# A change to a kernel

A Trainium2 kernel in raw Bass. Each change is traced through the code before it is run; then its result is given, and at the end why.

## The inputs

From the reference program:

~~~python
kernel_name = 'mk_recurrent_d2_jaxref_r8_e2d2df'
~~~

The reference program's inputs, by name, type and shape:

~~~text
L0_attn_x: float32 [2, 2048, 128]
L0_attn_Wq: float32 [128, 128]
L0_attn_bq: float32 [128]
L0_attn_Wk: float32 [128, 128]
L0_attn_bk: float32 [128]
L0_attn_Wv: float32 [128, 128]
L0_attn_bv: float32 [128]
L0_attn_Wo: float32 [128, 128]
L0_attn_bo: float32 [128]
L0_attn_rw: float32 [16, 8, 64]
L0_ffn_Wg: float32 [128, 8]
L0_ffn_W1: float32 [8, 128, 256]
L0_ffn_b1: float32 [8, 256]
L0_ffn_W2: float32 [8, 256, 128]
L0_ffn_b2: float32 [8, 128]
L1_attn_rope_cos: float32 [508, 4]
L1_attn_rope_sin: float32 [508, 4]
L1_attn_wq: float32 [128, 128]
L1_attn_wk: float32 [128, 128]
L1_attn_wv: float32 [128, 128]
L1_attn_wo: float32 [128, 128]
L1_attn_q_norm_w: float32 [8]
L1_attn_k_norm_w: float32 [8]
L1_ffn_Wg: float32 [128, 8]
L1_ffn_bg: float32 [8]
L1_ffn_W1: float32 [8, 128, 512]
L1_ffn_W2: float32 [8, 512, 128]
~~~

## The kernel

This version passes the check below. Parts that the changes do not touch are left out, as marked.

~~~python
from contextlib import ExitStack
import concourse.bass as bass
from concourse import mybir
F32 = mybir.dt.float32
BF16 = mybir.dt.bfloat16
ALU = mybir.AluOpType
ACT = mybir.ActivationFunctionType
X_AXIS = mybir.AxisListType.X
P = 128
BATCH, SEQ, D = 2, 2048, 128
TOK = BATCH * SEQ
TILES = TOK // P
CHUNK = 512
CHUNKS = TOK // CHUNK
TPC = CHUNK // P
HEADS = 16
DK = D // HEADS
PAIRS = HEADS // 2
FEAT = 64
EXPERTS = 8
LN_EPS = 1e-5
EPS = 1e-6
PARTS = 3
# ... lines 24 to 29 stand in the diff
    pass
class Step:
    def __init__(self, turn, per_turn, number):
        self.turn, self.per_turn, self.number = turn, per_turn, number
    def __add__(self, n):
        return Step(self.turn, self.per_turn, self.number + n)
    def at(self, each, more):
        constant = self.number * each + more
        return constant if self.turn is None else self.turn * (self.per_turn * each) + constant
def bc(ap, shape):
# ... lines 40 to 46 stand in the diff
                for semaphore in taken:
                    pool.sem_clear(semaphore)
# ... lines 49 to 55 stand in the diff
    with ExitStack() as ctx:
        cleared = stage_semaphores(k, ctx, "consts_")("cleared")
        block = ctx.enter_context(nc.Block())
        @block.gpsimd
        def _(pool):
            pool.memset(k.ident[:, :], 0.0).then_inc(cleared, 1)
# ... lines 62 to 74 stand in the diff
            n += 2
            for part in range(PARTS):
                pool.affine_select(out=k.expert_rows[:, :, :], in_=k.expert_rows[:, :, :],
                                   compare_op=ALU.not_equal, fill=1.0, base=-EXPERTS * part,
                                   pattern=[[-1, EXPERTS], [0, P]], channel_multiplier=1).then_inc(cleared, 1)
                n += 1
                pool.wait_ge(cleared, n)
            for group in range(4):
                head = group % 2
                cols = k.sum_parity[:, 9 * head:9 * head + 9]
                pool.affine_select(out=cols, in_=cols, compare_op=ALU.not_equal, fill=1.0, base=-32 * group,
                                   pattern=[[-1, 9]], channel_multiplier=1).then_inc(cleared, 1)
                n += 1
                pool.wait_ge(cleared, n)
            pool.memset(k.pair_mask[0:FEAT, 0:DK], 1.0).then_inc(cleared, 1)
            pool.wait_ge(cleared, n + 1)
            pool.memset(k.pair_mask[FEAT:P, DK:2 * DK], 1.0).then_inc(cleared, 1)
# ... lines 92 to 104 stand in the diff
        summed, centred, squared, varred, rooted, scaled, normed, turned, evacuated = (
            sem(n) for n in ("summed", "centred", "squared", "varred", "rooted", "scaled", "normed",
                             "turned", "evacuated"))
        block = ctx.enter_context(nc.Block())
        if x_dram is not None:
            x_tiles = x_dram.rearrange("b (t p) d -> p (b t) d", p=P)
            @block.sync
            def _(sp):
                for g in range(GROUPS):
                    sp.dma_start(x[:, g * GT:(g + 1) * GT, :], x_tiles[:, g * GT:(g + 1) * GT, :]).then_inc(x_in[g], 16)
                k.load_weights(sp)
        def tiles(g):
            return slice(g * GT, (g + 1) * GT)
        @block.vector
        def _(dve):
            def centre(g):
                if x_dram is not None:
                    dve.wait_ge(x_in[g], 16)
                nc.vector.tensor_reduce(total[:, tiles(g)], x[:, tiles(g), :], X_AXIS, ALU.add).then_inc(summed, 1)
                dve.wait_ge(summed, 2 * g + 1)
                nc.vector.tensor_scalar(mean[:, tiles(g)], total[:, tiles(g)], 1.0 / D, None, ALU.mult).then_inc(summed, 1)
                dve.wait_ge(summed, 2 * g + 2)
                nc.vector.tensor_tensor(xc[:, tiles(g), :], x[:, tiles(g), :],
                                        bc(mean[:, tiles(g)].unsqueeze(2), [P, GT, D]), ALU.subtract).then_inc(centred, 1)
            def variance(g):
                dve.wait_ge(squared, g + 1)
                nc.vector.tensor_reduce(total[:, tiles(g)], sq[:, tiles(g), :], X_AXIS, ALU.add).then_inc(varred, 1)
                dve.wait_ge(varred, 2 * g + 1)
                nc.vector.tensor_scalar(var[:, tiles(g)], total[:, tiles(g)], 1.0 / D, LN_EPS, ALU.mult, ALU.add).then_inc(varred, 1)
                dve.wait_ge(rooted, g + 1)
                nc.vector.reciprocal(rstd[:, tiles(g)], root[:, tiles(g)]).then_inc(scaled, 1)
# ... lines 136 to 141 left out
        def _(pool):
            for g in range(GROUPS):
                pool.wait_ge(scaled, g + 1)
                nc.gpsimd.tensor_tensor(sq[:, tiles(g), :], xc[:, tiles(g), :],
                                        bc(rstd[:, tiles(g)].unsqueeze(2), [P, GT, D]), ALU.mult).then_inc(normed, 1)
        @block.scalar
        def _(act):
            def square(g):
                act.wait_ge(centred, g + 1)
                nc.scalar.activation(sq[:, tiles(g), :], xc[:, tiles(g), :], ACT.Square).then_inc(squared, 1)
            square(0)
            for g in range(GROUPS):
                if g + 1 < GROUPS:
                    square(g + 1)
                act.wait_ge(varred, 2 * g + 2)
                nc.scalar.activation(root[:, tiles(g)], var[:, tiles(g)], ACT.Sqrt).then_inc(rooted, 1)
            for c in range(CHUNKS):
                act.wait_ge(turned, c + 1)
                nc.scalar.activation(xnT[:, c * CHUNK:(c + 1) * CHUNK], bank[:, c % 8, :], ACT.Copy).then_inc(evacuated, 1)
        @block.tensor
        def _(pe):
            for c in range(CHUNKS):
                pe.wait_ge(normed, c // 2 + 1)
                for t in range(TPC):
                    mm = nc.tensor.transpose(bank[:, c % 8, t * P:(t + 1) * P], sq[:, c * TPC + t, :], k.ident[:, :])
                mm.then_inc(turned, 1)
def linear_attention(k, w, sT):
    nc = k.nc
    xnT, bank = k.xnT, k.bank
    FR = 8
    with ExitStack() as ctx:
        sem = stage_semaphores(k, ctx, "la_")
        sb = lambda name, shape: ctx.enter_context(nc.sbuf_tensor(f"la_{name}", shape, F32))
# ... lines 175 to 185 left out
            sem(n) for n in ("cleared", "q_ready", "k_ready", "v_ready", "q_out", "k_out", "v_out", "feat_ready",
                             "feat_out", "feat_used", "kv_out", "kvT_ready", "weights_out",
                             "den_step", "out_ready", "s_ready", "s_out"))
        block = ctx.enter_context(nc.Block())
        CB = CHUNKS // BATCH
        NF = 2 * TPC * CB
        Q_BANK, K_BANK, V_BANK, F_BANK, KV_BANK, T_BANK = 0, 1, 2, 3, 5, 7
        NUM_BANK, DEN_BANK, S_BANK = (0, 2), (1, 7), 5
# ... lines 194 to 196 left out
        def _(pool):
            pool.memset(v[:, :, :, :], 0.0).then_inc(cleared, 1)
            pool.wait_ge(cleared, 1)
            pool.memset(v[:, :, :, 2 * DK:2 * DK + 1], 1.0).then_inc(cleared, 1)
            pool.memset(num_w[:, :, :], 0.0).then_inc(cleared, 1)
            pool.memset(den_w[:, :, :], 0.0).then_inc(cleared, 1)
# ... lines 203 to 285 left out
        def _(act):
            k.wait_weights(act)
            for b in range(BATCH):
                for c in range(CB):
                    n = CB * b + c
                    act.wait_ge(q_ready, n + 1)
                    nc.scalar.activation(qT[:, n * CHUNK:(n + 1) * CHUNK], bank[:, Q_BANK, :], ACT.Identity,
                                         bias=w.bq[:, :]).then_inc(q_out, 1)
                    act.wait_ge(k_ready, n + 1)
                    nc.scalar.activation(kT[:, n * CHUNK:(n + 1) * CHUNK], bank[:, K_BANK, :], ACT.Identity,
                                         bias=w.bk[:, :]).then_inc(k_out, 1)
                act.wait_ge(feat_used, 2 * NF * b + NF)
                nc.scalar.activation(kvT[:, :, :], bank[:, KV_BANK:KV_BANK + 2, 0:P], ACT.Copy).then_inc(kv_out, 1)
                for c in range(CB):
                    n = CB * b + c
                    act.wait_ge(s_ready, n + 1)
                    nc.scalar.activation(sT[:, n * CHUNK:(n + 1) * CHUNK], bank[:, S_BANK + n % 2, :], ACT.Identity,
                                         bias=w.bo[:, :]).then_inc(s_out, 1)
        @block.vector
        def _(dve):
# ... lines 306 to 324 left out
            for b in range(BATCH):
# ... lines 326 to 335 left out
                turned = bank[:, T_BANK, 0:2 * P].rearrange("p (j e) -> p j e", e=32)
# ... lines 337 to 345 left out
def gates(k, tag, Wg, gT, gTf, bg=None, top=2):
    nc = k.nc
    bank, xnT = k.bank, k.xnT
    with ExitStack() as ctx:
        sem = stage_semaphores(k, ctx, f"{tag}_")
        sb = lambda name, shape, dt=F32: ctx.enter_context(nc.sbuf_tensor(f"{tag}_{name}", shape, dt))
        p = sb("probs", [P, TILES, EXPERTS])
        left = sb("left", [P, TILES, EXPERTS])
        hot = sb("hot", [P, TILES, EXPERTS])
        mask = sb("mask", [P, TILES, EXPERTS])
        one = sb("one", [P, TILES])
        col = sb("col", [P, EXPERTS])
        parts = sb("parts", [P, TILES, PARTS * EXPERTS], BF16)
        scored, stepped, exped, exp_ready, sum_ready, sum_done, gates_ready, turned, taken = (
            sem(n) for n in ("scored", "stepped", "exped", "exp_ready", "sum_ready", "sum_done", "gates_ready",
                             "turned", "taken"))
        block = ctx.enter_context(nc.Block())
        wide = [P, TILES, EXPERTS]
        LOGIT, SUM, TURN = 0, 1, 2
        per = 1024 // P
        @block.tensor
        def _(pe):
            k.wait_late(pe)
            for t in range(TILES):
                mm = nc.tensor.matmul(bank[:, LOGIT, t * EXPERTS:(t + 1) * EXPERTS], xnT[:, t * P:(t + 1) * P], Wg[:, :],
                                      start=True, stop=True)
            mm.then_inc(scored, 1)
            if top == 1:
                pe.wait_ge(sum_ready, 1)
                nc.tensor.matmul(bank[:, SUM, 0:EXPERTS], k.ones[:, :], col[:, :], start=True, stop=True).then_inc(sum_done, 1)
            pe.wait_ge(gates_ready, 1)
            for t in range(TILES):
                out = bank[:, TURN + t // per, :].bitcast(BF16)[0:PARTS * EXPERTS, (t % per) * P:(t % per + 1) * P]
                mm = nc.tensor.transpose(out, parts[:, t, :], k.identb[:, :])
                if t % per == per - 1:
                    mm.then_inc(turned, 1)
        @block.scalar
        def _(act):
            act.wait_ge(exp_ready, 1)
            nc.scalar.activation(p[:, :, :], left[:, :, :], ACT.Exp).then_inc(exped, 1)
            for n in range(TILES // per):
                act.wait_ge(turned, n + 1)
                src = bank[:, TURN + n, :].bitcast(BF16)[0:PARTS * EXPERTS, :]
                nc.scalar.activation(gT[:, n * per * P:(n + 1) * per * P], src, ACT.Copy).then_inc(taken, 1)
                if gTf is not None:
                    nc.scalar.activation(gTf[:, n * per * P:(n + 1) * per * P], src, ACT.Copy).then_inc(taken, 1)
        @block.vector
        def _(dve):
            n = 0
            def step(ins):
                nonlocal n
                ins.then_inc(stepped, 1)
                n += 1
                dve.wait_ge(stepped, n)
            tt, ts, red = nc.vector.tensor_tensor, nc.vector.tensor_scalar, nc.vector.tensor_reduce
            spread = lambda a: bc(a.unsqueeze(2), wide)
            k.wait_late(dve)
            dve.wait_ge(scored, 1)
# ... lines 404 to 408 left out
            tt(left[:, :, :], logits, spread(one[:, :]), ALU.subtract).then_inc(exp_ready, 1)
            dve.wait_ge(exped, 1)
# ... lines 411 to 427 left out
            if top == 1:
                red(col[:, :], p[:, :, :].rearrange("p t e -> p e t"), X_AXIS, ALU.add).then_inc(sum_ready, 1)
                dve.wait_ge(sum_done, 1)
                step(ts(col[:, :], bank[:, SUM, 0:EXPERTS], EPS, None, ALU.add))
                step(nc.vector.reciprocal(col[:, :], col[:, :]))
                step(tt(p[:, :, :], p[:, :, :], bc(col[:, :].unsqueeze(1), wide), ALU.mult))
                step(ts(p[:, :, :], p[:, :, :], float(TOK), None, ALU.mult))
            part = lambda i: parts[:, :, i * EXPERTS:(i + 1) * EXPERTS]
            step(nc.vector.tensor_copy(part(0), p[:, :, :]))
# ... lines 437 to 442 stand in the diff
    HB = hidden // P
    K = EXPERTS * HB
    R = 4
    with ExitStack() as ctx:
        sem = stage_semaphores(k, ctx, f"{tag}_")
        sb = lambda name, shape, dt=F32: ctx.enter_context(nc.sbuf_tensor(f"{tag}_{name}", shape, dt))
        gs = sb("gate", [P, 2, CHUNK])
        hs = sb("hidden", [P, R, CHUNK])
        hg = sb("gated", [P, R, CHUNK])
        g_ready, g_out, h_ready, h_out, hg_out, hg_used, y_out = (
            sem(n) for n in ("g_ready", "g_out", "h_ready", "h_out", "hg_out", "hg_used", "y_out"))
        block = ctx.enter_context(nc.Block())
        G_BANK, H_BANK, Y_BANK = (1, 2), (3, 4, 5, 7), 6
# ... lines 456 to 458 left out
        def _(pe):
            k.wait_late(pe)
            with pe.Fori(0, CHUNKS, 1) as i:
                x_in = xnT[:, bass.ds(i * CHUNK, CHUNK)]
                def second(n):
                    if n == 0:
                        pe.wait_ge(y_out, i + Y_FREE)
# ... lines 466 to 469 left out
                    mm = nc.tensor.matmul(bank[:, Y_BANK, :], W2[:, n, :], hg[:, n % R, :],
                                          start=(n == 0 and b2 is None), stop=(n == K - 1))
                    mm.then_inc(hg_used, 1)
                for n in range(K):
                    e, hb = n // HB, n % HB
                    if hb == 0:
                        pe.wait_ge(g_out, i * EXPERTS + (e - 1 + G_FREE))
                    pe.wait_ge(h_out, i * K + (n - R + 1 + H_FREE))
                    nc.tensor.matmul(bank[:, H_BANK[n % R], :], W1[:, n * P:(n + 1) * P], x_in,
                                     start=True, stop=True).then_inc(h_ready, 1)
# ... lines 480 to 487 left out
        def _(act):
            k.wait_late(act)
            act.sem_inc(g_out, G_FREE)
            act.sem_inc(h_out, H_FREE)
            act.sem_inc(y_out, Y_FREE)
            with act.Fori(0, CHUNKS, 1) as i:
                for n in range(K):
# ... lines 495 to 501 left out
                    if b1 is None:
                        ins = nc.scalar.activation(hs[:, n % R, :], bank[:, H_BANK[n % R], :], ACT.Relu)
                    else:
                        ins = nc.scalar.activation(hs[:, n % R, :], bank[:, H_BANK[n % R], :], ACT.Relu, bias=b1[:, n:n + 1])
# ... lines 506 to 509 left out
        def _(dve):
            dve.sem_inc(hg_out, HG_FREE)
            with dve.Fori(0, CHUNKS, 1) as i:
                for n in range(K):
                    e = n // HB
                    dve.wait_ge(g_out, i * EXPERTS + (e + 1 + G_FREE))
                    dve.wait_ge(h_out, i * K + (n + 1 + H_FREE))
                    dve.wait_ge(hg_used, i * K + (n - R + 1 + USED_FREE))
                    nc.vector.tensor_tensor(hg[:, n % R, :], hs[:, n % R, :], gs[:, e % 2, :], ALU.mult).then_inc(hg_out, 1)
        @block.gpsimd
        def _(pool):
            pool.sem_inc(hg_used, USED_FREE)
def add_gated(k, sT, gT):
    nc = k.nc
    bank = k.bank
    with ExitStack() as ctx:
        sem = stage_semaphores(k, ctx, "add_")
        product, turned, added = sem("product"), sem("turned"), sem("added")
        block = ctx.enter_context(nc.Block())
        @block.vector
        def _(dve):
            for c in range(CHUNKS + 1):
                if c < CHUNKS:
                    at = slice(c * CHUNK, (c + 1) * CHUNK)
                    nc.vector.tensor_tensor(sT[:, at], sT[:, at], gT[:, at], ALU.mult).then_inc(product, 1)
                if c:
                    dve.wait_ge(turned, c)
                    x = k.x[:, (c - 1) * TPC:c * TPC, :].rearrange("p t d -> p (t d)")
                    nc.vector.tensor_tensor(x, x, bank[:, (c - 1) % 8, :], ALU.add).then_inc(added, 1)
        @block.tensor
        def _(pe):
            for c in range(CHUNKS):
                pe.wait_ge(product, c + 1)
                for t in range(TPC):
                    at = (c * TPC + t) * P
                    mm = nc.tensor.transpose(bank[:, c % 8, t * P:(t + 1) * P], sT[:, at:at + P], k.ident[:, :])
                mm.then_inc(turned, 1)
# ... lines 547 to 551 left out
    bank, xnT = k.bank, k.xnT
    NG = SEQ // CHUNK
    with ExitStack() as ctx:
        sem = stage_semaphores(k, ctx, f"op{b}_")
        sb = lambda name, shape, dt=F32: ctx.enter_context(nc.sbuf_tensor(f"op{b}_{name}", shape, dt))
# ... lines 557 to 560 left out
        total, root, rstd = (st[:, i] for i in range(3))
# ... lines 562 to 564 left out
            sem(n) for n in ("cleared", "projected", "squared", "stat", "rooted", "scaled", "weighted", "roped",
                             "cast1", "left1", "cast2", "split_ready", "v_out", "turned", "taken_a", "taken_d"))
        block = ctx.enter_context(nc.Block())
        proj = bank[:, 0:TPC, :]
        qk_psum = [proj[:, :, i * D:(i + 1) * D].rearrange("p t (h e) -> p t h e", e=DK) for i in range(2)]
        flat = lambda t, i: t[:, i].rearrange("p t h e -> p (t h) e")
# ... lines 571 to 703 left out
def softmax_attention(k, b, QT, KT, V, attn):
    nc = k.nc
    bank = k.bank
# ... lines 707 to 710 left out
    R = 3
    PR = 8
    S_BANK, M_BANK, O_BANK, T_BANK = 0, 3, 6, 7
    AHEAD = 20
    SHIFTS_AFTER = 6
    with ExitStack() as ctx:
        sem = stage_semaphores(k, ctx, f"at{b}_")
        sb = lambda name, shape, dt=F32: ctx.enter_context(nc.sbuf_tensor(f"at{b}_{name}", shape, dt))
# ... lines 719 to 721 left out
        probs = sb("probs", [P, PR, CHUNK])
        tops = sb("tops", [P, 2, 2 * TPC, QC])
        neg = sb("neg", [P, 2 * TPC])
        left = sb("left", [P, 2, 2 * TPC])
# ... lines 726 to 730 left out
            sem(n) for n in ("cleared", "copy_allowed", "q_loaded", "k_loaded", "v_loaded", "m_ready", "m_out", "neg_ready",
                             "shift_step", "shift_ready", "shiftT_ready", "shift_in", "s_ready", "p_ready", "p_used",
                             "sums_out", "turned", "inv_ready", "attn_out", "pair_done"))
        block = ctx.enter_context(nc.Block())
# ... lines 735 to 737 left out
        ahead.turn = None
# ... lines 739 to 767 left out
            def load(pair, par):
                before_copy()
                chosen = lambda t, rows: t[rows, bass.ds(pair.at(1, 0), 1), :].rearrange("p a t -> p (a t)")
                nc.gpsimd.tensor_copy(queries[par][:, :], chosen(QT, slice(0, P))).then_inc(q_loaded, 1)
                pool.wait_ge(q_loaded, pair.at(1, 1))
                for h in range(2):
                    rows = slice(h * HEAD_ROWS, (h + 1) * HEAD_ROWS)
                    before_copy()
                    nc.gpsimd.tensor_copy(keys[par][h][rows, :], chosen(KT, rows)).then_inc(k_loaded, 1)
                    pool.wait_ge(k_loaded, pair.at(2, h + 1))
                before_copy()
                for h in range(2):
                    src = V[:, :, bass.ds(pair.at(2 * DK, h * DK), DK)]
                    nc.gpsimd.tensor_copy(values[par][:, :, h, 0:DK], src).then_inc(v_loaded, 1)
# ... lines 782 to 814 left out
        def _(pe):
# ... lines 816 to 858 left out
            def pair_steps(pair, chunk, par, final):
                for c in range(QC):
# ... lines 861 to 893 left out
                    for t in range(TPC):
                        mm = nc.tensor.matmul(bank[:, T_BANK, 256 + 18 * t:256 + 18 * (t + 1)], sumsT[:, t * P:(t + 1) * P],
# ... lines 896 to 903 left out
        def _(act):
            def take_shifts(m, par, c):
                act.wait_ge(shiftT_ready, m.at(1, 1))
                for h in range(2):
                    rows = slice(h * HEAD_ROWS + SHIFT, h * HEAD_ROWS + SHIFT + PARTS)
                    nc.scalar.activation(queries[par][rows, c * CHUNK:(c + 1) * CHUNK],
                                         bank[rows, T_BANK, 0:CHUNK // 2].bitcast(BF16), ACT.Copy).then_inc(shift_in, 1)
            def exponential(n, s):
# ... lines 912 to 914 left out
                nc.scalar.activation(probs[:, s % PR, :], bank[:, S_BANK + s % R, :], ACT.Exp).then_inc(p_ready, 1)
# ... lines 916 to 918 left out
            def pair_steps(pair, chunk, par, final):
                for c in range(QC):
# ... lines 921 to 929 left out
                    nc.scalar.activation(sumsT[:, :], bank[:, O_BANK, :], ACT.Copy).then_inc(sums_out, 1)
            turns(act, pair_steps)
        @block.vector
        def _(dve):
            TAKEN = AHEAD + G
            def maxima(m, of):
# ... lines 936 to 939 left out
                if of[-1] == S - 1:
# ... lines 941 to 943 left out
                    nc.vector.tensor_reduce(neg[:, :], tops[:, m.number % 2], X_AXIS, ALU.max, negate=True).then_inc(neg_ready, 1)
            maxima(Step(None, 0, 0), range(S))
            maxima(Step(None, 0, 1), range(TAKEN))
            def pair_steps(pair, chunk, par, final):
                for c in range(QC):
                    n = chunk + c
                    if not (final and c == QC - 1):
                        maxima(n + 1, range(TAKEN, S))
                    if not (final and c >= QC - 2):
                        maxima(two_on(n), range(TAKEN))
                    dve.wait_ge(turned, n.at(1, 1))
                    sums = bank[:, T_BANK, 256:256 + 18 * TPC].rearrange("p (t h e) -> p t h e", h=2, e=DK + 1)
                    nc.vector.reciprocal(inv[:, :].rearrange("p (t h) -> p t h", h=2), sums[:, :, :, DK]).then_inc(inv_ready, 1)
                    dve.wait_ge(inv_ready, n.at(1, 1))
                    to = attn[:, c * TPC:(c + 1) * TPC, bass.ds(pair.at(2 * DK, 0), 2 * DK)]
                    nc.vector.tensor_tensor(to.rearrange("p t (h e) -> p t h e", h=2), sums[:, :, :, 0:DK],
# ... lines 960 to 966 stand in the diff
    with ExitStack() as ctx:
        sem = stage_semaphores(k, ctx, f"fin{b}_")
# ... lines 969 to 1012 stand in the diff
                sp.wait_ge(added, c + 1)
                t0 = (b * NG + c) * TPC
                sp.dma_start(out_tiles[:, t0:t0 + TPC, :], k.x[:, t0:t0 + TPC, :]).then_inc(stored, 16)
            sp.wait_ge(stored, 16 * NG)
def build(nc, a, out):
    with ExitStack() as whole:
        def sb(ctx, name, shape, dt=F32):
            return ctx.enter_context(nc.sbuf_tensor(name, shape, dt))
        k, w = Core(), Core()
        k.nc = nc
        k.whole = whole
        k.bank = whole.enter_context(nc.psum_tensor("bank", [P, 8, CHUNK], F32))
        k.x = sb(whole, "x", [P, TILES, D])
        k.xnT = sb(whole, "xnT", [P, TOK])
        k.ident = sb(whole, "ident", [P, P])
        k.identb = sb(whole, "identb", [P, P], BF16)
        k.ones = sb(whole, "ones", [P, P])
        k.expert_rows = sb(whole, "expert_rows", [PARTS * EXPERTS, EXPERTS, P], BF16)
        k.sum_parity = sb(whole, "sum_parity", [P, 18])
        k.pair_mask = sb(whole, "pair_mask", [P, 2 * DK])
        k.weight_rank = sb(whole, "weight_rank", [P, EXPERTS])
        w.wqkv = sb(whole, "wqkv", [P, 3 * D])
        w.woT = sb(whole, "woT", [P, D])
        w.norm_w = sb(whole, "norm_w", [P, 2, DK])
        w.cos = sb(whole, "cos", [P, TPC, DK // 2])
        w.sin = sb(whole, "sin", [P, TPC, DK // 2])
        w.Wg1 = sb(whole, "Wg1", [P, EXPERTS])
# ... lines 1040 to 1046 stand in the diff
        W11 = sb(second, "W11", [P, EXPERTS * hidden1])
        W21 = sb(second, "W21", [P, n1, D])
        first = ExitStack()
        w.Wq, w.Wk, w.Wv = (sb(first, n, [P, D]) for n in ("Wq", "Wk", "Wv"))
        w.Wo = sb(first, "Wo", [P, 2, D])
        w.rw = sb(first, "rw", [P, HEADS * FEAT])
        w.bq, w.bk, w.bo = (sb(first, n, [P, 1]) for n in ("bq", "bk", "bo"))
        w.bv = sb(first, "bv", [P, D])
        Wg0 = sb(first, "Wg0", [P, EXPERTS])
        W10 = sb(first, "W10", [P, EXPERTS * hidden0])
        W20 = sb(first, "W20", [P, n0, D])
        b10 = sb(first, "b10", [P, n0])
        b20 = sb(first, "b20", [PARTS * EXPERTS, D])
        sT = sb(first, "sT", [P, TOK])
        column = lambda v: v.rearrange("(p o) -> p o", o=1)
        spread = lambda v: v.rearrange("(o n) -> o n", o=1).partition_broadcast(P)
# ... lines 1063 to 1068 left out
        late_loads = [(Wg0[:, :], a["L0_ffn_Wg"]),
                      (W10[:, :].rearrange("p (e h) -> p e h", e=EXPERTS), a["L0_ffn_W1"].rearrange("e d h -> d e h")),
                      (W20[:, :, :], a["L0_ffn_W2"].rearrange("e (b p) d -> p (e b) d", p=P)),
                      (b10[:, :], a["L0_ffn_b1T"])]
        late_loads += [(b20[EXPERTS * i:EXPERTS * (i + 1), :], a["L0_ffn_b2"]) for i in range(PARTS)]
        late_loads += [(w.Wg1[:, :], a["L1_ffn_Wg"]), (w.bg1[:, :], spread(a["L1_ffn_bg"])),
                       (w.wqkv[:, 0:D], a["L1_attn_wqT"]), (w.wqkv[:, D:2 * D], a["L1_attn_wkT"]),
                       (w.wqkv[:, 2 * D:3 * D], a["L1_attn_wvT"]), (w.woT[:, :], a["L1_attn_woT"]),
                       (w.norm_w[:, 0, :], spread(a["L1_attn_q_norm_w"])), (w.norm_w[:, 1, :], spread(a["L1_attn_k_norm_w"])),
# ... lines 1078 to 1089 stand in the diff
        k.wait_weights = lambda eng: eng.wait_ge(early, 16 * len(early_loads))
        k.wait_late = lambda eng: eng.wait_ge(late, 16 * len(late_loads))
        k.clear = [(w.rw[:, :], 0.0), (w.Wo[:, :, :], 0.0), (w.cos[:, :, :], 1.0), (w.sin[:, :, :], 0.0)]
        constants(k)
        normalise(k, "ln0", a["L0_attn_x"])
        linear_attention(k, w, sT)
        with ExitStack() as ctx:
# ... lines 1097 to 1110 stand in the diff
                QT = sb(ctx, f"QT{b}", [P, PAIRS, SEQ], BF16)
                KT = sb(ctx, f"KT{b}", [P, PAIRS, SEQ], BF16)
                V = sb(ctx, f"V{b}", [P, SEQ // P, D])
# ... lines 1114 to 1120 stand in the diff
    import concourse.bacc as _bacc
    from concourse import mybir as _mybir
    from concourse.bass_utils import run_bass_kernel_spmd as _run
    nc = _bacc.Bacc("TRN2", target_bir_lowering=False, num_devices=1)
    arrays, args = {}, {}
    for name, a in inputs.items():
        a = _np.asarray(a)
        if name in _TURNED:
            name, a = _TURNED[name], a.T
# ... lines 1130 to 1134 left out
    out = nc.dram_tensor("out_dram", (BATCH, SEQ, D), F32, kind="ExternalOutput").ap()
# ... lines 1136 to 1138 left out
~~~

## The check

Each version is built for the chip and then run in the instruction-level simulator with its race detector on. The run must end, and the outputs must be finite and agree with the reference within bounds. A version can fail by a data race, a semaphore race, a deadlock, NaN or inf, wrong values, a read of memory that it has not written, or a refusal by the build. The simulator fills memory that was never written with NaN and refuses most reads of bytes that still belong to an earlier tile.

## Change 1, to the kernel above

~~~diff
--- before.py
+++ after.py
@@ -24,6 +24,8 @@
 GROUPS = 4
 GT = TILES // GROUPS
 ROPE = 508
+SLOT_TILES = TILES + EXPERTS - 1
+SLOTS = SLOT_TILES * P
 HEAD_ROWS = 64
 SHIFT = 32
 class Core:
@@ -40,7 +42,9 @@
     return ap.to_broadcast(shape)
 def stage_semaphores(k, ctx, stage):
     nc, taken = k.nc, []
-    def clear():
+    def clear(failed, *_):
+        if failed:
+            return
         with nc.Block() as block:
             @block.gpsimd
             def _(pool):
@@ -49,7 +53,7 @@
     def sem(name):
         taken.append(ctx.enter_context(nc.semaphore(stage + name)))
         return taken[-1]
-    ctx.callback(clear)
+    ctx.push(clear)
     return sem
 def constants(k):
     nc = k.nc
@@ -62,13 +66,19 @@
             pool.memset(k.identb[:, :], 0.0).then_inc(cleared, 1)
             pool.memset(k.expert_rows[:, :, :], 0.0).then_inc(cleared, 1)
             pool.memset(k.ones[:, :], 1.0)
+            pool.memset(k.before[:, :], 1.0).then_inc(cleared, 1)
+            pool.memset(k.zeros[:, :], 0.0).then_inc(k.zeros_ready, 1)
+            pool.iota(k.number[:, :], [[1, SLOT_TILES]], base=0, channel_multiplier=0, allow_small_or_imprecise_dtypes=True)
+            pool.iota(k.tile_start[:, :], [[P, TILES]], base=0, channel_multiplier=0, allow_small_or_imprecise_dtypes=True)
             for ap, value in k.clear:
                 pool.memset(ap, value)
             pool.memset(k.sum_parity[:, :], 0.0).then_inc(cleared, 1)
             pool.memset(k.pair_mask[:, :], 0.0).then_inc(cleared, 1)
             pool.memset(k.weight_rank[:, :], 0.0).then_inc(cleared, 1)
-            n = 6
+            n = 7
             pool.wait_ge(cleared, n)
+            pool.affine_select(out=k.before[:, :], in_=k.before[:, :], compare_op=ALU.is_ge, fill=0.0, base=-1,
+                               pattern=[[1, P]], channel_multiplier=-1)
             for m in (k.ident, k.identb):
                 pool.affine_select(out=m[:, :], in_=m[:, :], compare_op=ALU.not_equal, fill=1.0, base=0,
                                    pattern=[[-1, P]], channel_multiplier=1).then_inc(cleared, 1)
@@ -92,13 +102,13 @@
             pool.wait_ge(cleared, n + 2)
             for e in range(EXPERTS):
                 pool.memset(k.weight_rank[:, e:e + 1], float(EXPERTS - e))
-def normalise(k, tag, x_dram=None):
+def normalise(k, tag, x_dram=None, rows=None):
     nc = k.nc
     x, xnT, bank = k.x, k.xnT, k.bank
     with ExitStack() as ctx:
         sem = stage_semaphores(k, ctx, f"{tag}_")
         xc = ctx.enter_context(nc.sbuf_tensor(f"{tag}_centred", [P, TILES, D], F32))
-        sq = ctx.enter_context(nc.sbuf_tensor(f"{tag}_squares", [P, TILES, D], F32))
+        sq = rows if rows is not None else ctx.enter_context(nc.sbuf_tensor(f"{tag}_squares", [P, TILES, D], F32))
         st = ctx.enter_context(nc.sbuf_tensor(f"{tag}_stats", [P, 5, TILES], F32))
         total, mean, var, root, rstd = (st[:, i, :] for i in range(5))
         x_in = [sem(f"x_in{g}") for g in range(GROUPS)]
@@ -437,6 +447,227 @@
             step(tt(left[:, :, :], p[:, :, :], part(0), ALU.subtract))
             step(nc.vector.tensor_copy(part(1), left[:, :, :]))
             tt(part(2), left[:, :, :], part(1), ALU.subtract).then_inc(gates_ready, 1)
+def route(k, tag, Wg, bg, rows, r, sorted_dram):
+    nc = k.nc
+    bank, xnT = k.bank, k.xnT
+    with ExitStack() as ctx:
+        sem = stage_semaphores(k, ctx, f"{tag}_")
+        sb = lambda name, shape, dt=F32: ctx.enter_context(nc.sbuf_tensor(f"{tag}_{name}", shape, dt))
+        p = sb("probs", [P, TILES, EXPERTS])
+        left = sb("left", [P, TILES, EXPERTS])
+        hot = sb("hot", [P, TILES, EXPERTS])
+        counts = [sb(f"counts{i}", [P, TILES, EXPERTS]) for i in range(2)]
+        over = sb("over", [P, EXPERTS, TILES])
+        upto = sb("upto", [P, EXPERTS, EXPERTS])
+        tiles = sb("tiles", [P, 3, EXPERTS])
+        past = sb("past", [P, SLOT_TILES, EXPERTS])
+        at = sb("at", [P, SLOT_TILES])
+        one = sb("one", [P, TILES])
+        col = sb("col", [P, EXPERTS])
+        scored, stepped, exped, exp_ready, sum_ready, sum_done, hot_ready, counted, slot_ready, scattered = (
+            sem(n) for n in ("scored", "stepped", "exped", "exp_ready", "sum_ready", "sum_done", "hot_ready",
+                             "counted", "slot_ready", "scattered"))
+        block = ctx.enter_context(nc.Block())
+        wide = [P, TILES, EXPERTS]
+        LOGIT, SUM, WITHIN, TOTAL = 0, 1, 2, 3
+        NW = TILES * EXPERTS
+        @block.tensor
+        def _(pe):
+            for t in range(TILES):
+                mm = nc.tensor.matmul(bank[:, LOGIT, t * EXPERTS:(t + 1) * EXPERTS], xnT[:, t * P:(t + 1) * P], Wg[:, :],
+                                      start=True, stop=True)
+            mm.then_inc(scored, 1)
+            pe.wait_ge(hot_ready, 1)
+            flat = hot[:, :, :].rearrange("p t e -> p (t e)")
+            nc.tensor.matmul(bank[:, WITHIN, 0:NW], k.before[:, :], flat, start=True, stop=True)
+            nc.tensor.matmul(bank[:, TOTAL, 0:NW], k.ones[:, :], flat, start=True, stop=True).then_inc(counted, 1)
+            pe.wait_ge(sum_ready, 1)
+            nc.tensor.matmul(bank[:, SUM, 0:EXPERTS], k.ones[:, :], col[:, :], start=True, stop=True).then_inc(sum_done, 1)
+        @block.scalar
+        def _(act):
+            act.wait_ge(exp_ready, 1)
+            nc.scalar.activation(p[:, :, :], left[:, :, :], ACT.Exp).then_inc(exped, 1)
+        @block.gpsimd
+        def _(pool):
+            pool.wait_ge(k.zeros_stored, 16 * 8)
+            pool.wait_ge(slot_ready, 1)
+            for t in range(TILES):
+                pool.indirect_dma_start(sorted_dram, bass.IndirectOffsetOnAxis(ap=r.slot[:, t:t + 1], axis=0),
+                                        rows[:, t, :], None).then_inc(scattered, 16)
+            pool.wait_ge(scattered, 16 * TILES)
+        @block.vector
+        def _(dve):
+            n = 0
+            def step(ins):
+                nonlocal n
+                ins.then_inc(stepped, 1)
+                n += 1
+                dve.wait_ge(stepped, n)
+            tt, ts, red, cp = nc.vector.tensor_tensor, nc.vector.tensor_scalar, nc.vector.tensor_reduce, nc.vector.tensor_copy
+            spread = lambda a: bc(a.unsqueeze(2), wide)
+            in_bank = lambda i: bank[:, i, 0:NW].rearrange("p (t e) -> p t e", e=EXPERTS)
+            number = k.number[:, 0:EXPERTS]
+            tt(upto[:, :, :], bc(number.unsqueeze(2), [P, EXPERTS, EXPERTS]), bc(number.unsqueeze(1), [P, EXPERTS, EXPERTS]), ALU.is_ge)
+            dve.wait_ge(scored, 1)
+            step(tt(p[:, :, :], in_bank(LOGIT), bc(bg[:, :].unsqueeze(1), wide), ALU.add))
+            step(red(one[:, :], p[:, :, :], X_AXIS, ALU.max))
+            tt(left[:, :, :], p[:, :, :], spread(one[:, :]), ALU.subtract).then_inc(exp_ready, 1)
+            dve.wait_ge(exped, 1)
+            step(red(one[:, :], p[:, :, :], X_AXIS, ALU.add))
+            step(nc.vector.reciprocal(one[:, :], one[:, :]))
+            step(tt(p[:, :, :], p[:, :, :], spread(one[:, :]), ALU.mult))
+            step(red(one[:, :], p[:, :, :], X_AXIS, ALU.max))
+            step(tt(hot[:, :, :], p[:, :, :], spread(one[:, :]), ALU.is_equal))
+            step(tt(hot[:, :, :], hot[:, :, :], bc(k.weight_rank[:, :].unsqueeze(1), wide), ALU.mult))
+            step(red(one[:, :], hot[:, :, :], X_AXIS, ALU.max))
+            tt(hot[:, :, :], hot[:, :, :], spread(one[:, :]), ALU.is_equal).then_inc(hot_ready, 1)
+            dve.wait_ge(counted, 1)
+            step(cp(counts[0][:, :, :], in_bank(TOTAL)))
+            i, d = 0, 1
+            while d < TILES:
+                cp(counts[1 - i][:, 0:d, :], counts[i][:, 0:d, :])
+                step(tt(counts[1 - i][:, d:TILES, :], counts[i][:, d:TILES, :], counts[i][:, 0:TILES - d, :], ALU.add))
+                i, d = 1 - i, 2 * d
+            total = counts[i][:, TILES - 1, :]
+            mine, end, start = (tiles[:, j, :] for j in range(3))
+            step(tt(over[:, :, :], bc(total.unsqueeze(2), [P, EXPERTS, TILES]), bc(k.tile_start[:, :].unsqueeze(1), [P, EXPERTS, TILES]), ALU.is_gt))
+            step(red(mine, over[:, :, :], X_AXIS, ALU.add))
+            step(tt(upto[:, :, :], upto[:, :, :], bc(mine.unsqueeze(1), [P, EXPERTS, EXPERTS]), ALU.mult))
+            step(red(end, upto[:, :, :], X_AXIS, ALU.add))
+            step(tt(start, end, mine, ALU.subtract))
+            step(ts(start, start, float(P), None, ALU.mult))
+            step(tt(left[:, :, :], counts[i][:, :, :], bc(start.unsqueeze(1), wide), ALU.add))
+            step(tt(left[:, :, :], left[:, :, :], in_bank(TOTAL), ALU.subtract))
+            step(tt(left[:, :, :], left[:, :, :], in_bank(WITHIN), ALU.add))
+            step(tt(left[:, :, :], left[:, :, :], hot[:, :, :], ALU.mult))
+            step(red(one[:, :], left[:, :, :], X_AXIS, ALU.add))
+            cp(r.slot[:, :], one[:, :]).then_inc(slot_ready, 1)
+            step(tt(past[:, :, :], bc(k.number[:, :].unsqueeze(2), [P, SLOT_TILES, EXPERTS]), bc(end.unsqueeze(1), [P, SLOT_TILES, EXPERTS]), ALU.is_ge))
+            step(red(at[:, :], past[:, :, :], X_AXIS, ALU.add))
+            step(ts(at[:, :], at[:, :], float(EXPERTS - 1), float(r.hidden), ALU.min, ALU.mult))
+            cp(r.weight_at[:, :], at[:, :])
+            step(tt(p[:, :, :], p[:, :, :], hot[:, :, :], ALU.mult))
+            red(col[:, :], p[:, :, :].rearrange("p t e -> p e t"), X_AXIS, ALU.add).then_inc(sum_ready, 1)
+            dve.wait_ge(sum_done, 1)
+            step(ts(col[:, :], bank[:, SUM, 0:EXPERTS], EPS, None, ALU.add))
+            step(nc.vector.reciprocal(col[:, :], col[:, :]))
+            step(tt(p[:, :, :], p[:, :, :], bc(col[:, :].unsqueeze(1), wide), ALU.mult))
+            step(ts(p[:, :, :], p[:, :, :], float(TOK), None, ALU.mult))
+            red(r.gate[:, :], p[:, :, :], X_AXIS, ALU.add)
+def sorted_experts(k, tag, W1, W2, r, rows, sorted_dram, made_dram):
+    nc = k.nc
+    bank = k.bank
+    HB = r.hidden // P
+    GROUP_OF = 13
+    NG = SLOT_TILES // GROUP_OF
+    assert NG * GROUP_OF == SLOT_TILES
+    with ExitStack() as ctx:
+        sem = stage_semaphores(k, ctx, f"{tag}_")
+        sb = lambda name, shape, dt=F32: ctx.enter_context(nc.sbuf_tensor(f"{tag}_{name}", shape, dt))
+        slots = sb("slots", [P, SLOT_TILES, D])
+        slotsT = sb("slotsT", [P, SLOTS])
+        xT = sb("xT", [P, P])
+        h = sb("h", [P, r.hidden])
+        hT = sb("hT", [P, r.hidden])
+        x_in = [sem(f"x_in{g}") for g in range(NG)]
+        gathered = [sem(f"gathered{g}") for g in range(GROUPS)]
+        (x_turned, xT_out, x_ready, h_ready, h_out, h_turned, hT_out, y_ready, y_out, y_stored,
+         scaled) = (sem(n) for n in ("x_turned", "xT_out", "x_ready", "h_ready", "h_out", "h_turned", "hT_out", "y_ready",
+                                     "y_out", "y_stored", "scaled"))
+        x_allowed = sem("x_allowed")
+        block = ctx.enter_context(nc.Block())
+        H_BANK, HT_BANK, Y_BANK = 0, 1, 2
+        NT = -(-SLOT_TILES // TPC)
+        T_BANKS = 4
+        dram_tiles = lambda d, g: d[g * GROUP_OF * P:(g + 1) * GROUP_OF * P, :].rearrange("(j p) d -> p j d", p=P)
+        group = lambda g: slots[:, g * GROUP_OF:(g + 1) * GROUP_OF, :]
+        in_bank = lambda n: min(TPC, SLOT_TILES - n * TPC)
+        @block.sync
+        def _(sp):
+            for g in range(NG):
+                sp.dma_start(group(g), dram_tiles(sorted_dram, g)).then_inc(x_in[g], 16)
+            for g in range(NG):
+                sp.wait_ge(y_out, (g + 1) * GROUP_OF)
+                sp.dma_start(dram_tiles(made_dram, g), group(g)).then_inc(y_stored, 16)
+        @block.tensor
+        def _(pe):
+            for n in range(NT):
+                if n >= T_BANKS:
+                    pe.wait_ge(xT_out, n - T_BANKS + 1)
+                pe.wait_ge(x_in[min(n * TPC + in_bank(n) - 1, SLOT_TILES - 1) // GROUP_OF], 16)
+                for i in range(in_bank(n)):
+                    mm = nc.tensor.transpose(bank[:, 3 + n % T_BANKS, i * P:(i + 1) * P], slots[:, n * TPC + i, :], k.ident[:, :])
+                mm.then_inc(x_turned, 1)
+            def hidden(j, at):
+                pe.wait_ge(x_ready, j + 1)
+                nc.tensor.matmul(bank[:, H_BANK, 0:r.hidden], xT[:, :], W1[:, bass.ds(at, r.hidden)], start=True, stop=True).then_inc(h_ready, 1)
+            def turn(j):
+                pe.wait_ge(h_out, j + 1)
+                for i in range(HB):
+                    mm = nc.tensor.transpose(bank[:, HT_BANK, i * P:(i + 1) * P], h[:, i * P:(i + 1) * P], k.ident[:, :])
+                mm.then_inc(h_turned, 1)
+            def made(j, at):
+                pe.wait_ge(hT_out, j + 1)
+                for i in range(HB):
+                    mm = nc.tensor.matmul(bank[:, Y_BANK, 0:D], hT[:, i * P:(i + 1) * P], W2[:, bass.ds(at + i * P, D)],
+                                          start=(i == 0), stop=(i == HB - 1))
+                mm.then_inc(y_ready, 1)
+            load = lambda j: pe.value_load(r.weight_at[0:1, j], min_val=0, max_val=(EXPERTS - 1) * r.hidden)
+            hidden(0, load(slice(0, 1)))
+            turn(0)
+            with pe.Fori(0, SLOT_TILES - 1, 1) as i:
+                now, before = load(bass.ds(i + 1, 1)), load(bass.ds(i, 1))
+                hidden(i + 1, now)
+                pe.wait_ge(y_out, i)
+                made(i, before)
+                turn(i + 1)
+            pe.wait_ge(y_out, SLOT_TILES - 1)
+            made(SLOT_TILES - 1, load(slice(SLOT_TILES - 1, SLOT_TILES)))
+        @block.gpsimd
+        def _(pool):
+            pool.wait_ge(xT_out, NT)
+            nc.gpsimd.tensor_copy(xT[:, :], slotsT[:, 0:P]).then_inc(x_ready, 1)
+            with pool.Fori(0, SLOT_TILES - 1, 1) as i:
+                pool.wait_ge(h_ready, i + 1)
+                pool.sem_inc(x_allowed, 1)
+                nc.gpsimd.tensor_copy(xT[:, :], slotsT[:, bass.ds(i * P + P, P)]).then_inc(x_ready, 1)
+            pool.wait_ge(y_stored, 16 * NG)
+            for t in range(TILES):
+                pool.indirect_dma_start(rows[:, t, :], None, made_dram,
+                                        bass.IndirectOffsetOnAxis(ap=r.slot[:, t:t + 1], axis=0)).then_inc(gathered[t // GT], 16)
+        @block.scalar
+        def _(act):
+            for n in range(0, NT, 2):
+                act.wait_ge(x_turned, n + 1)
+                nc.scalar.activation(slotsT[:, n * CHUNK:n * CHUNK + in_bank(n) * P], bank[:, 3 + n % T_BANKS, 0:in_bank(n) * P],
+                                     ACT.Copy).then_inc(xT_out, 1)
+                if n + 1 < NT:
+                    act.wait_ge(x_turned, n + 2)
+                    nc.scalar.activation(slotsT[:, (n + 1) * CHUNK:(n + 1) * CHUNK + in_bank(n + 1) * P],
+                                         bank[:, 3 + (n + 1) % T_BANKS, 0:in_bank(n + 1) * P], ACT.Copy).then_inc(xT_out, 1)
+            def relu(j):
+                act.wait_ge(h_ready, j + 1)
+                nc.scalar.activation(h[:, :], bank[:, H_BANK, 0:r.hidden], ACT.Relu).then_inc(h_out, 1)
+            def keep(j, to):
+                act.wait_ge(y_ready, j + 1)
+                nc.scalar.activation(to.rearrange("p a d -> p (a d)"), bank[:, Y_BANK, 0:D], ACT.Copy).then_inc(y_out, 1)
+            relu(0)
+            with act.Fori(0, SLOT_TILES - 1, 1) as i:
+                relu(i + 1)
+                keep(i, slots[:, bass.ds(i, 1), :])
+            keep(SLOT_TILES - 1, slots[:, SLOT_TILES - 1:SLOT_TILES, :])
+            for g in range(GROUPS):
+                act.wait_ge(scaled, g + 1)
+                nc.scalar.activation(rows[:, g * GT:(g + 1) * GT, :], rows[:, g * GT:(g + 1) * GT, :], ACT.Silu)
+        @block.vector
+        def _(dve):
+            with dve.Fori(0, SLOT_TILES, 1) as i:
+                dve.wait_ge(h_turned, i + 1)
+                nc.vector.tensor_copy(hT[:, :], bank[:, HT_BANK, 0:r.hidden]).then_inc(hT_out, 1)
+            for g in range(GROUPS):
+                dve.wait_ge(gathered[g], 16 * GT)
+                part = rows[:, g * GT:(g + 1) * GT, :]
+                nc.vector.tensor_tensor(part, part, bc(r.gate[:, g * GT:(g + 1) * GT].unsqueeze(2), [P, GT, D]), ALU.mult).then_inc(scaled, 1)
 def experts(k, tag, W1, W2, gT, hidden, out, b1=None, b2=None, gTf=None):
     nc = k.nc
     bank, xnT = k.bank, k.xnT
@@ -960,7 +1191,7 @@
                                             bc(inv[:, :].rearrange("p (t h) -> p t h", h=2).unsqueeze(3), [P, TPC, 2, DK]),
                                             ALU.mult).then_inc(attn_out, 1)
             turns(dve, pair_steps)
-def finish(k, b, w, attn, gT, out_dram):
+def finish(k, b, w, attn, g_rows, out_dram):
     nc = k.nc
     bank = k.bank
     NG = SEQ // CHUNK
@@ -969,44 +1200,38 @@
         sb = lambda name, shape: ctx.enter_context(nc.sbuf_tensor(f"fin{b}_{name}", shape, F32))
         attnT = sb("attnT", [P, NG, CHUNK])
         product = sb("product", [P, NG, CHUNK])
-        turned, taken, projected, gated, back, added, stored = (
-            sem(n) for n in ("turned", "taken", "projected", "gated", "back", "added", "stored"))
+        turned, taken, projected, gated, added, stored = (
+            sem(n) for n in ("turned", "taken", "projected", "gated", "added", "stored"))
         block = ctx.enter_context(nc.Block())
         out_tiles = out_dram.rearrange("b (t p) d -> p (b t) d", p=P)
         @block.tensor
         def _(pe):
-            for c in range(NG + 2):
+            for c in range(NG + 1):
                 if c < NG:
                     for t in range(TPC):
-                        mm = nc.tensor.transpose(bank[:, c % 2, t * P:(t + 1) * P], attn[:, c * TPC + t, :], k.ident[:, :])
-                        if c >= 2 and t == 0:
-                            pass
+                        mm = nc.tensor.transpose(bank[:, c, t * P:(t + 1) * P], attn[:, c * TPC + t, :], k.ident[:, :])
                     mm.then_inc(turned, 1)
-                if 0 <= c - 1 < NG:
+                if c:
                     pe.wait_ge(taken, c)
-                    nc.tensor.matmul(bank[:, 2 + (c - 1) % 2, :], w.woT[:, :], attnT[:, c - 1, :], start=True, stop=True).then_inc(projected, 1)
-                if c >= 2:
-                    pe.wait_ge(gated, c - 1)
                     for t in range(TPC):
-                        mm = nc.tensor.transpose(bank[:, 4 + (c - 2), t * P:(t + 1) * P], product[:, c - 2, t * P:(t + 1) * P], k.ident[:, :])
-                    mm.then_inc(back, 1)
+                        mm = nc.tensor.matmul(bank[:, NG + c - 1, t * P:(t + 1) * P], attnT[:, c - 1, t * P:(t + 1) * P], w.woT[:, :],
+                                              start=True, stop=True)
+                    mm.then_inc(projected, 1)
         @block.scalar
         def _(act):
             for c in range(NG):
                 act.wait_ge(turned, c + 1)
-                nc.scalar.activation(attnT[:, c, :], bank[:, c % 2, :], ACT.Copy).then_inc(taken, 1)
+                nc.scalar.activation(attnT[:, c, :], bank[:, c, :], ACT.Copy).then_inc(taken, 1)
         @block.vector
         def _(dve):
-            for c in range(NG + 1):
-                if c < NG:
-                    dve.wait_ge(projected, c + 1)
-                    at = SEQ * b + c * CHUNK
-                    nc.vector.tensor_tensor(product[:, c, :], bank[:, 2 + c % 2, :], gT[:, at:at + CHUNK], ALU.mult).then_inc(gated, 1)
-                if c:
-                    dve.wait_ge(back, c)
-                    t0 = (b * NG + c - 1) * TPC
-                    x = k.x[:, t0:t0 + TPC, :].rearrange("p t d -> p (t d)")
-                    nc.vector.tensor_tensor(x, x, bank[:, 4 + (c - 1), :], ALU.add).then_inc(added, 1)
+            def flat(a, c):
+                t0 = (b * NG + c) * TPC
+                return a[:, t0:t0 + TPC, :].rearrange("p t d -> p (t d)")
+            for c in range(NG):
+                dve.wait_ge(projected, c + 1)
+                nc.vector.tensor_tensor(product[:, c, :], bank[:, NG + c, :], flat(g_rows, c), ALU.mult).then_inc(gated, 1)
+                dve.wait_ge(gated, c + 1)
+                nc.vector.tensor_tensor(flat(k.x, c), flat(k.x, c), product[:, c, :], ALU.add).then_inc(added, 1)
         @block.sync
         def _(sp):
             for c in range(NG):
@@ -1040,7 +1265,21 @@
         w.bg1 = sb(whole, "bg1", [P, EXPERTS])
         early = whole.enter_context(nc.semaphore("early_weights_in"))
         late = whole.enter_context(nc.semaphore("late_weights_in"))
-        g1T = sb(whole, "g1T", [P, TOK])
+        g_rows = sb(whole, "g_rows", [P, TILES, D])
+        g0T = g_rows[:, :, :].rearrange("p t d -> p (t d)")
+        k.before = sb(whole, "before", [P, P])
+        k.zeros = sb(whole, "zeros", [P, SLOTS * D // P // 8])
+        k.number = sb(whole, "number", [P, SLOT_TILES])
+        k.tile_start = sb(whole, "tile_start", [P, TILES])
+        k.zeros_ready = whole.enter_context(nc.semaphore("zeros_ready"))
+        k.zeros_stored = whole.enter_context(nc.semaphore("zeros_stored"))
+        sorted_dram = nc.dram_tensor("sorted_tokens", (SLOTS, D), F32).ap()
+        made_dram = nc.dram_tensor("made_of_sorted", (SLOTS, D), F32).ap()
+        r = Core()
+        r.hidden = a["L1_ffn_W1"].shape[2]
+        r.gate = sb(whole, "gate1", [P, TILES])
+        r.slot = sb(whole, "slot", [P, TILES], mybir.dt.uint32)
+        r.weight_at = sb(whole, "weight_at", [P, SLOT_TILES], mybir.dt.int32)
         hidden0, hidden1 = a["L0_ffn_W1"].shape[2], a["L1_ffn_W1"].shape[2]
         n0, n1 = EXPERTS * hidden0 // P, EXPERTS * hidden1 // P
         second = ExitStack()
@@ -1078,12 +1317,16 @@
                        (W11[:, :].rearrange("p (e h) -> p e h", e=EXPERTS), a["L1_ffn_W1"].rearrange("e d h -> d e h")),
                        (W21[:, :, :], a["L1_ffn_W2"].rearrange("e (b p) d -> p (e b) d", p=P))]
         lead = TPC * P - ROPE
-        for r, name in ((w.cos, "L1_attn_rope_cos"), (w.sin, "L1_attn_rope_sin")):
-            late_loads += [(r[lead:P, 0, :], a[name][0:P - lead, :]),
-                           (r[:, 1:TPC, :], a[name][P - lead:ROPE, :].rearrange("(t p) f -> p t f", p=P))]
+        for table, name in ((w.cos, "L1_attn_rope_cos"), (w.sin, "L1_attn_rope_sin")):
+            late_loads += [(table[lead:P, 0, :], a[name][0:P - lead, :]),
+                           (table[:, 1:TPC, :], a[name][P - lead:ROPE, :].rearrange("(t p) f -> p t f", p=P))]
         def load_weights(sp):
             for to, of in early_loads:
                 sp.dma_start(to, of).then_inc(early, 16)
+            sp.wait_ge(k.zeros_ready, 1)
+            zero_rows = sorted_dram.rearrange("a d -> (a d)").rearrange("(i p f) -> i p f", i=8, p=P)
+            for i in range(8):
+                sp.dma_start(zero_rows[i], k.zeros[:, :]).then_inc(k.zeros_stored, 16)
             for to, of in late_loads:
                 sp.dma_start(to, of).then_inc(late, 16)
         k.load_weights = load_weights
@@ -1097,14 +1340,12 @@
             gT = sb(ctx, "g0_parts", [PARTS * EXPERTS, TOK], BF16)
             gTf = sb(ctx, "g0_parts32", [PARTS * EXPERTS, TOK])
             gates(k, "gate0", Wg0, gT, gTf, top=2)
-            experts(k, "ffn0", W10, W20, gT, hidden0, g1T, b10, b20, gTf)
-        add_gated(k, sT, g1T)
+            experts(k, "ffn0", W10, W20, gT, hidden0, g0T, b10, b20, gTf)
+        add_gated(k, sT, g0T)
         first.close()
-        normalise(k, "ln1")
-        with ExitStack() as ctx:
-            gT = sb(ctx, "g1_parts", [PARTS * EXPERTS, TOK], BF16)
-            gates(k, "gate1", w.Wg1, gT, None, w.bg1, top=1)
-            experts(k, "ffn1", W11, W21, gT, hidden1, g1T)
+        normalise(k, "ln1", rows=g_rows)
+        route(k, "route", w.Wg1, w.bg1, g_rows, r, sorted_dram)
+        sorted_experts(k, "ffn1", W11, W21[:, :, :].rearrange("p n d -> p (n d)"), r, g_rows, sorted_dram, made_dram)
         second.close()
         for b in range(BATCH):
             with ExitStack() as ctx:
@@ -1114,7 +1355,7 @@
                 attn = sb(ctx, f"attn{b}", [P, SEQ // P, D])
                 attention_operands(k, b, w, QT, KT, V)
                 softmax_attention(k, b, QT, KT, V, attn)
-                finish(k, b, w, attn, g1T, out)
+                finish(k, b, w, attn, g_rows, out)
 _TURNED = {"L1_attn_wq": "L1_attn_wqT", "L1_attn_wk": "L1_attn_wkT", "L1_attn_wv": "L1_attn_wvT", "L1_attn_wo": "L1_attn_woT"}
 def kernel(**inputs):
     import numpy as _np
~~~

### Trace

1. Hunks in order.
 - New `SLOT_TILES` = 32+8-1 = 39 and `SLOTS` = 4992.
 - `clear` becomes an exit function pushed on the stack.
 - `constants` gains `before`, `zeros`, `number`, `tile_start`; the `cleared` count goes 6 to 7.
 - `normalise` may use `rows` in place of `squares`.
 - New `route`: banks 0-3, a scatter to `sorted_dram`.
 - New `sorted_experts`: banks 0-6, a gather into `rows`.
 - `finish` works on token rows, banks 0-7, and drops `back`.
 - `build` adds buffers, two DRAM tensors and two semaphores, renames the loop variable to `table`, and stores zeros in `load_weights`.

2. `clear(failed, *_)` under `ctx.push`: the stack calls it with the exception type, None on success, so the clearing block still runs. It returns None, so nothing is swallowed.

3. Constants. Increments before the wait: ident, identb, expert_rows, before, sum_parity, pair_mask, weight_rank = 7, matching `n = 7`. `zeros` increments its own semaphore. The select on `before` keeps 1 where j-p-1 >= 0, so before[p,j]=1 for p<j. The matmul contracts over p, giving the count of earlier tokens in the tile: an exclusive rank. The two iotas and this select are read only in later blocks.

4. Zeros. `k.zeros` is 4992*128/128/8 = 624 columns; 8*128*624 = 638976 = 4992*128. SP waits `zeros_ready` 1, then 8 DMAs of 16 give 128, and Pool waits `16 * 8` before scattering. Does a scatter overtake a zero store? The full count means all landed, as the Trainium skill's DMA page states, so no.

5. `ln1` with `rows=g_rows`. `g0T` is a view of the same bytes, last read in `add_gated`, a finished block. The squares are read by `variance` before `scaled`, and Pool overwrites after `scaled`. So `g_rows` ends as the normalised tokens in [p, t, d].

6. `route`, waits. `k.wait_late` is absent here. Who covers Wg1, bg1, W11, W21? All are in `late_loads`, and PE and DVE both waited for the full count in `gates` for "gate0". Covered.

7. `route`, arithmetic. `counts` is doubled at d = 1, 2, 4, 8, 16, giving inclusive prefixes over 32 tiles; each round ends in a `step` wait. The unsignalled `cp` and the first `upto` precede a signalled DVE instruction on the same engine, whose queue the Trainium skill's PSUM page calls strict FIFO, and a wait on that later instruction precedes the reads. `over` counts t with total > 128t, that is ceil(total/128). `end` is the inclusive tile sum and `start` = (end-mine)*128. Slot = start + inclusive - tile total + rank, masked by `hot` and summed. Largest tile sum is 39, so the slots fit in 4992 and are unique. `past` counts experts ended by tile j; min 7, times hidden, gives the W1 column.

8. `route`, cross-engine. `left` to ACT by `exp_ready`, `p` back by `exped`; `hot` to PE by `hot_ready`, banks 2 and 3 back by `counted`, which rides on the second matmul. `sum_ready` and `sum_done` close `col`, with SUM in bank 1. DVE reads of banks 2 and 3 come while PE can write only bank 1. No collision. Each `tt` has at most one PSUM input.

9. The 32 scatters: do they overlap in DRAM? They are in flight together, but each row index is distinct (step 7), so no byte is written twice. Whether the detector resolves the offsets is not in the code; the addresses themselves are disjoint. Pool waits 16*32 before the block ends.

10. `sorted_experts`, load and turn. NT = 10; the last bank holds 3 tiles. n=0 waits x_in[0]; n=3 (tiles 12-15) waits x_in[1], tile 12 having been covered at n=0; n=6 (24-27) waits x_in[2]; n=9 is tiles 36-38. Bank 3+n%4 is reused at n=4 after `xT_out` >= 1, at n=9 after >= 6. Pool starts after 10.

11. The main loop, i=0: PE has done hidden(0) and turn(0). hidden(1) needs `x_ready` 2, given by Pool after `h_ready` 1. Bank 0 may be rewritten because turn(0) waited `h_out` 1. `y_out` >= 0 is met at once. made(0) waits `hT_out` 1; turn(1) waits `h_out` 2. ACT runs relu(1), waiting `h_ready` 2, then keep(0), waiting `y_ready` 1. No cycle. i=20: made(20) waits `y_out` 20, keep(19) from ACT's previous trip. i=37: hidden(38), made(37), turn(38); after it `y_out` 38, then made(38), keep(38).

12. Single buffers. `h` is rewritten by relu(i+1) after `h_ready` i+2, whose matmul follows turn(i) on PE, and matmuls complete in program order (the Trainium skill's TensorE page). `hT` is rewritten after turn(i+1), which follows made(i). Bank 1 is rewritten after made(i) waited `hT_out` i+1. `xT` is rewritten after `h_ready`. `x_allowed` has no waiter; Pool increments and Pool clears it after the block.

13. Weights index. `weight_at` holds e*hidden, and W2 flattened has e*HB*128 = e*hidden, so both operands use one `weight_at` value per tile; the maximum 7*hidden plus hidden stays inside. W1 reads by `bass.ds(at, r.hidden)` need hidden <= 512, which `bank[:, H_BANK, 0:r.hidden]` presumes.

14. Write-back. `keep` overwrites `slots` long after the transposes. SP stores groups at `y_out` 13, 26, 39. Pool waits `y_stored` 48 before gathering, DVE waits 128 per group of 8 tiles, ACT waits `scaled`. All 4992 rows of `made_dram` were written; padding rows were zero.

15. Is the final `ACT.Silu` the same function as before? The old output activation is in omitted lines of `experts`; that cannot be confirmed. The gate multiplied before W2 and after W2 agree by linearity, ffn1 having no biases.

16. `finish`. Transposes to banks 0-3, products to 4-7, each once per batch. The swapped operands give attn @ woT in token rows, matching `g_rows`. DVE waits `gated` before adding. Four start=True matmuls in one bank accumulate nothing.

17. Space: `whole` grows by about 3.7 KB, `ln1` loses 16 KB, and slots plus slotsT take 39936 bytes with the first-layer weights freed. The full total cannot be formed from the printed lines.

18. Weighing: no fault was reached. The riskiest new access is the unordered scatters into `sorted_dram`, closed by distinct slots and `pool.wait_ge(scattered, 16 * TILES)`; remaining doubts are the unseen activation and space. The expected outcome is a pass.

Verdict before the run: it passes the check (chance of passing: 76 in 100).

### Result

The version passed the check.

## Why change 1 passed

A near version failed with a semaphore race:

~~~text
SemaphoreRace: DVE (I-3546) waits for semaphore $190 ffn1_gathered >= 128, which can be met by Pool (I-3383) (incremented it to 16), Pool (I-3386) (incremented it to 32), Pool (I-3389) (incremented it to 48), Pool (I-3392) (incremented it to 64), Pool (I-3395) (incremented it to 80), Pool (I-3398) (incremented it to 96), Pool (I-3401) (incremented it to 112), Pool (I-3404) (incremented it to 128) and also by Pool (I-3425) (incremented it to 240), Pool (I-3428) (incremented it to 256), Pool (I-3431) (incremented it to 272), Pool (I-3434) (incremented it to 288), Pool (I-3437) (incremented it to 304), Pool (I-3440) (incremented it to 320), Pool (I-3443) (incremented it to 336), Pool (I-3446) ( [cut]
~~~

From that version to this one:

~~~diff
--- before.py
+++ after.py
@@ -571,7 +571,8 @@
         hT = sb("hT", [P, r.hidden])
         x_in = [sem(f"x_in{g}") for g in range(NG)]
-        (x_turned, xT_out, x_ready, h_ready, h_out, h_turned, hT_out, y_ready, y_out, y_stored, gathered,
+        gathered = [sem(f"gathered{g}") for g in range(GROUPS)]
+        (x_turned, xT_out, x_ready, h_ready, h_out, h_turned, hT_out, y_ready, y_out, y_stored,
          scaled) = (sem(n) for n in ("x_turned", "xT_out", "x_ready", "h_ready", "h_out", "h_turned", "hT_out", "y_ready",
-                                     "y_out", "y_stored", "gathered", "scaled"))
+                                     "y_out", "y_stored", "scaled"))
         x_allowed = sem("x_allowed")
         block = ctx.enter_context(nc.Block())
@@ -634,5 +635,5 @@
             for t in range(TILES):
                 pool.indirect_dma_start(rows[:, t, :], None, made_dram,
-                                        bass.IndirectOffsetOnAxis(ap=r.slot[:, t:t + 1], axis=0)).then_inc(gathered, 16)
+                                        bass.IndirectOffsetOnAxis(ap=r.slot[:, t:t + 1], axis=0)).then_inc(gathered[t // GT], 16)
         @block.scalar
         def _(act):
@@ -665,5 +666,5 @@
                 nc.vector.tensor_copy(hT[:, :], bank[:, HT_BANK, 0:r.hidden]).then_inc(hT_out, 1)
             for g in range(GROUPS):
-                dve.wait_ge(gathered, 16 * GT * (g + 1))
+                dve.wait_ge(gathered[g], 16 * GT)
                 part = rows[:, g * GT:(g + 1) * GT, :]
                 nc.vector.tensor_tensor(part, part, bc(r.gate[:, g * GT:(g + 1) * GT].unsqueeze(2), [P, GT, D]), ALU.mult).then_inc(scaled, 1)
~~~

The place that could most easily have broken is the gather at the end of `sorted_experts`. Pool issues 32 indirect DMAs with no wait between them, and DVE starts on a group of 8 tiles while later gathers are still in flight. The passing version gives each group its own semaphore: `.then_inc(gathered[t // GT], 16)` against `dve.wait_ge(gathered[g], 16 * GT)`. Eight increments of 16 make 128, the semaphore's whole total, so the wait can be met only when all eight have landed.

The near version counted all 32 gathers on one `gathered` and waited for `16 * GT * (g + 1)`. Its message shows DVE waiting for `ffn1_gathered >= 128`, which Pool (I-3404) can meet at 128 and later gathers such as Pool (I-3425) also can. The rule is on the Trainium skill's DMA page: DMAs in flight together complete in no fixed order, and when they share a semaphore a later one's increments can fill the count before an earlier one's data has landed. DVE could then have multiplied rows that were not yet gathered. The message reports the semaphore race; stale rows on a chip are not run.

The scatter may share `scattered` because Pool waits only for its total, `16 * TILES`.

The trace in hindsight. Step 14 decided it, though thinly: it counted "DVE waits 128 per group of 8 tiles" without saying why each group needs its own semaphore, and step 18 named the scatters as riskiest instead.

Step 7 holds: for `upto` and the unsignalled `cp`, a `step` wait on a later DVE instruction precedes each read. That wait is needed, since the Vector page warns that issue order alone does not make a read-after-write safe.

Steps 15 and 17 rested on left-out lines; the pass settles the activation's values and the space for this check.

To carry over. Where several DMAs are in flight on one semaphore, check each wait against the total: a wait for part of it can be met by later DMAs that are ordered neither after the wait nor after the increments it counts, so each group waited for separately then needs its own semaphore.
